# A change to a kernel

A Trainium2 kernel in Tile. Each change is traced through the code before it is run; then its result is given, and at the end why.

## The inputs

From the reference program:

~~~python
kernel_name = 'mk_gnn_ffn_d4_gnn_r16_f70b1a'
~~~

The reference program's inputs, by name, type and shape:

~~~text
x: float32 [3125, 256]
src: int32 [103125]
dst: int32 [103125]
edge_attr_64: float32 [103125, 64]
edge_type_8: int32 [103125]
edge_weight: float32 [103125]
node_type_4: int32 [3125]
L0_gnn_w: float32 [256, 256]
L0_gnn_b: float32 [256]
L0_ffn_sW1: float32 [256, 256]
L0_ffn_sb1: float32 [256]
L0_ffn_sW2: float32 [256, 128]
L0_ffn_sb2: float32 [128]
L0_ffn_sW3: float32 [128, 256]
L0_ffn_sb3: float32 [256]
L0_ffn_eW1: float32 [4, 256, 128]
L0_ffn_eb1: float32 [4, 128]
L0_ffn_eW2: float32 [4, 128, 64]
L0_ffn_eb2: float32 [4, 64]
L0_ffn_eW3: float32 [4, 64, 256]
L0_ffn_eb3: float32 [4, 256]
L0_ffn_gW: float32 [256, 4]
L0_ffn_gb: float32 [4]
L1_gnn_k_linears: float32 [4, 256, 256]
L1_gnn_q_linears: float32 [4, 256, 256]
L1_gnn_v_linears: float32 [4, 256, 256]
L1_gnn_a_linears: float32 [4, 256, 256]
L1_gnn_relation_att: float32 [8, 4, 64, 64]
L1_gnn_relation_msg: float32 [8, 4, 64, 64]
L1_gnn_relation_pri: float32 [8, 4]
L1_gnn_skip: float32 [4]
L1_ffn_gamma: float32 [256]
L1_ffn_beta: float32 [256]
L1_ffn_Wr: float32 [256, 8]
L1_ffn_br: float32 [8]
L1_ffn_W1: float32 [8, 256, 512]
L1_ffn_b1: float32 [8, 512]
L1_ffn_W2: float32 [8, 512, 256]
L1_ffn_b2: float32 [8, 256]
L2_gnn_Wq: float32 [256, 256]
L2_gnn_Wk: float32 [256, 256]
L2_gnn_Wv: float32 [256, 256]
L2_gnn_W1: float32 [64, 256]
L2_gnn_b1: float32 [256]
L2_gnn_W2: float32 [256, 8]
L2_gnn_b2: float32 [8]
L2_gnn_Wo: float32 [256, 256]
L2_gnn_bo: float32 [256]
L2_ffn_Wr: float32 [256, 8]
L2_ffn_br: float32 [8]
L2_ffn_ln_g: float32 [8, 256]
L2_ffn_ln_b: float32 [8, 256]
L2_ffn_W1: float32 [8, 256, 1024]
L2_ffn_b1: float32 [8, 1024]
L2_ffn_W2: float32 [8, 1024, 256]
L2_ffn_b2: float32 [8, 256]
L3_gnn_W: float32 [256, 256]
L3_gnn_a_src: float32 [256]
L3_gnn_a_dst: float32 [256]
L3_gnn_bias: float32 [256]
L3_ffn_Wr: float32 [256, 8]
L3_ffn_br: float32 [8]
L3_ffn_W1: float32 [8, 256, 256]
L3_ffn_b1: float32 [8, 256]
L3_ffn_g1: float32 [8, 256]
L3_ffn_be1: float32 [8, 256]
L3_ffn_m1: float32 [8, 256]
L3_ffn_v1: float32 [8, 256]
L3_ffn_W2: float32 [8, 256, 256]
L3_ffn_b2: float32 [8, 256]
L3_ffn_g2: float32 [8, 256]
L3_ffn_be2: float32 [8, 256]
L3_ffn_m2: float32 [8, 256]
L3_ffn_v2: float32 [8, 256]
L3_ffn_Wo: float32 [8, 256, 256]
L3_ffn_bo: float32 [8, 256]
~~~

## The kernel

This version passes the check below. Parts that the changes do not touch are left out, as marked.

~~~python
from contextlib import ExitStack
import concourse.bass as bass
import concourse.tile as tile
from concourse import mybir
from concourse.masks import make_identity
F = mybir.dt.float32
I32 = mybir.dt.int32
U32 = mybir.dt.uint32
AF = mybir.ActivationFunctionType
OP = mybir.AluOpType
AX = mybir.AxisListType
BF = mybir.dt.bfloat16
PSUM = bass.MemoryType.PSUM
DRAM = bass.MemoryType.DRAM
P = 128
N, NT = 3125, 25
NP = NT * P
E, ET = 103125, 808
EP = ET * P
C = 8
NCH = ET // C
D = 256
GROUPS = [list(range(t, min(t + 4, NT))) for t in range(0, NT, 4)]
SUM_TABLES = 4
SOFTMAX_TABLES = 8
BIG = 1e30
SKIPPED = 1 << 20
CAPS = [
    67, 44, 42, 40, 39, 38, 37, 36, 36, 35, 34, 34, 33, 33, 32, 31, 31, 30, 30, 29, 28, 27, 26, 25, 22,
]
OFFS = [sum(CAPS[:i]) for i in range(NT)]
KS = sum(CAPS)
KMAX = 44
CH = 4
STEP = 2048
BATCHES = [*(range(i, i + 5) for i in range(0, 20, 5)), range(20, 23), range(23, NT)]
# ... lines 37 to 40 left out
class Net:
    def __init__(self, ctx, tc, a, out):
        self.tc, self.nc, self.a, self.out = tc, tc.nc, a, out
        nc = self.nc
        keep = self.keep = ctx.enter_context(tc.tile_pool(name="keep", bufs=1))
        self.x = keep.tile([P, NT, D], F, name="x")
        self.ident = keep.tile([P, P], F, name="ident")
        make_identity(nc, self.ident)
        self.before = keep.tile([P, P], F, name="before")
# ... lines 50 to 59 left out
        self.row_et = keep.tile([P, KS], I32, name="row_et")
        self.row_src = keep.tile([P, KS], I32, name="row_src")
        self.weight = keep.tile([P, KS], F, name="weight")
        dram = ctx.enter_context(tc.tile_pool(name="keep_d", bufs=1, space=DRAM))
# ... lines 64 to 120 left out
    def layernorm(self, pool, src, name, out=None):
# ... lines 122 to 182 left out
    def groups_transposed(self, pool, psum, z, name, scale=None, shift=None):
# ... lines 184 to 220 left out
        nc.vector.tensor_reduce(m, s, axis=AX.X, op=OP.max)
# ... lines 222 to 225 left out
        nc.vector.tensor_reduce(m, s, axis=AX.X, op=OP.add)
        nc.vector.reciprocal(m, m)
        nc.vector.tensor_tensor(s, s, m.unsqueeze(2).to_broadcast([P, nt, n_out]), op=OP.mult)
# ... lines 229 to 231 left out
        at = pool.tile([P, nt, 8], U32, name="top_i")
# ... lines 233 to 253 left out
    def by_places(self, pool, places, w):
        nc, nt, parts = self.nc, w.shape[2], []
        for k in range(2):
# ... lines 257 to 260 left out
            parts.append(h)
        nc.vector.tensor_tensor(parts[0], parts[0], parts[1], op=OP.add)
        return parts[0]
    def top2_weights(self, pool, v):
        return self.by_places(pool, *self.top2(pool, v))
    def gather(self, pool, name, table, index):
        t = pool.tile([P, table.shape[1]], F, name=name)
        self.nc.gpsimd.indirect_dma_start(
            out=t, out_offset=None, in_=table,
            in_offset=bass.IndirectOffsetOnAxis(ap=index, axis=0),
# ... lines 271 to 278 left out
    def repeated(self, pool, rows, col_f, ch):
        nc = self.nc
        cnt = pool.tile([P, C], F, name="rep_cnt")
        for c in range(C):
            scr = pool.tile([P, P], F, name="rep_scr")
            nc.vector.scalar_tensor_tensor(
                scr, rows[:, c * P : (c + 1) * P], col_f[:, ch * C + c : ch * C + c + 1],
                self.before, op0=OP.is_equal, op1=OP.mult, accum_out=cnt[:, c : c + 1],
# ... lines 287 to 291 left out
        rows = self.edge_rows(pool, "dst", ch)
        rep = self.repeated(pool, rows, self.dst_f, ch)
        self.nc.vector.scalar_tensor_tensor(
            self.first_dst[:, cs], rep, float(SKIPPED), self.dst_f[:, cs], op0=OP.mult, op1=OP.add
        )
    def counting(self, pool):
        iota = pool.tile([P, P], F, name="iota")
        self.nc.gpsimd.iota(
            iota, pattern=[[1, P]], base=0, channel_multiplier=0,
# ... lines 301 to 307 stand in the diff
        w_col = sp.tile([P, ET], F, name="deg_w")
        nc.sync.dma_start(w_col, self.a["w_col"])
        part_i = sp.tile([P, 2, ET], I32, name="part_i")
        nc.vector.tensor_scalar(
            part_i[:, 0, :], src_i, 7, None, op0=OP.logical_shift_right
        )
        nc.vector.tensor_scalar(
            part_i[:, 1, :], src_i, P - 1, None, op0=OP.bitwise_and
        )
# ... lines 317 to 328 stand in the diff
            lo = wp.tile([P, C, P], F, name="lo")
            nc.vector.tensor_tensor(
                lo, iota.unsqueeze(1).to_broadcast([P, C, P]),
                part[:, 1, cs].unsqueeze(2).to_broadcast([P, C, P]), op=OP.is_equal,
            )
            nc.vector.tensor_tensor(
                hi, iota[:, :NT].unsqueeze(1).to_broadcast([P, C, NT]),
                part[:, 0, cs].unsqueeze(2).to_broadcast([P, C, NT]), op=OP.is_equal,
            )
            nc.vector.tensor_tensor(
                hi, hi, w_col[:, cs].unsqueeze(2).to_broadcast([P, C, NT]), op=OP.mult
# ... lines 340 to 348 left out
        nc.tensor.transpose(deg_p, deg_t, self.ident[:NT, :NT])
        pos = sp.tile([P, NT], F, name="deg_pos")
        nc.vector.tensor_scalar(pos, deg_p, 0.0, None, op0=OP.is_gt)
        nc.vector.tensor_scalar(dinv, deg_p, 1e-34, None, op0=OP.max)
        nc.scalar.activation(dinv, dinv, AF.Sqrt)
        nc.vector.reciprocal(dinv, dinv)
        nc.vector.tensor_tensor(dinv, dinv, pos, op=OP.mult)
    def gnn0_any(self):
        nc, tc, a = self.nc, self.tc, self.a
        with ExitStack() as ctx:
            self.load_edges(ctx.enter_context(tc.tile_pool(name="g0_edges", bufs=1)))
            pool = ctx.enter_context(tc.tile_pool(name="g0", bufs=1))
            dram = ctx.enter_context(tc.tile_pool(name="g0_dram", bufs=1, space=DRAM))
            table = dram.tile([NP, D], F, name="g0_table")
            sums = [dram.tile([NP + P, D], F, name=f"g0_sum{k}") for k in range(SUM_TABLES)]
            w_col = pool.tile([P, ET], F, name="w_col")
            nc.sync.dma_start(w_col, a["w_col"])
            b_all = self.row_of_all(pool, a["L0_gnn_b"], "g0_b")
            dinv = pool.tile([P, NT], F, name="dinv")
            spare = pool.tile([P, 1], F, name="spare")
            nc.gpsimd.iota(
# ... lines 370 to 398 left out
            with ExitStack() as sub:
                wp = sub.enter_context(tc.tile_pool(name="g0_w", bufs=8))
                psum = sub.enter_context(tc.tile_pool(name="g0_q", bufs=4, space=PSUM))
                for ch in range(NCH):
# ... lines 403 to 412 left out
                    for c in range(C):
                        t = ch * C + c
                        msg = self.gather(wp, "msg", table, self.dst_i[:, t : t + 1])
                        same = wp.tile([P, P], F, name="same")
# ... lines 417 to 424 left out
                        nc.gpsimd.indirect_dma_start(
                            out=sums[t % SUM_TABLES],
                            out_offset=bass.IndirectOffsetOnAxis(ap=to[:, c : c + 1], axis=0),
                            in_=u, in_offset=None, compute_op=OP.add,
                        )
            with ExitStack() as sub:
                wp = sub.enter_context(tc.tile_pool(name="g0_f", bufs=2))
                for g in GROUPS:
                    n = len(g)
                    parts = []
# ... lines 435 to 465 left out
    def edge_softmax(self, heads, q, q_idx, kv, kv_idx, tables, scale=None, more=None):
        nc, tc = self.nc, self.tc
        hd = D // heads
        width = heads * (hd + 1)
        with ExitStack() as sub:
# ... lines 471 to 473 left out
            extra = more(sub) if more else None
            for ch in range(NCH):
                rows = self.edge_rows(wp, "dst", ch)
                add = extra(ch) if extra else None
                for c in range(C):
# ... lines 479 to 481 left out
                    same = wp.tile([P, P], F, name="same")
# ... lines 483 to 497 left out
                    most = wp.tile([P, heads], F, name="most")
# ... lines 499 to 527 left out
                    av = acc[:, :width].rearrange("p (h d) -> p h d", h=heads)
# ... lines 529 to 533 left out
                    nc.gpsimd.indirect_dma_start(
                        out=tables[t % SOFTMAX_TABLES],
                        out_offset=bass.IndirectOffsetOnAxis(
# ... lines 537 to 542 left out
        rows = pool.tile([P, 4, SOFTMAX_TABLES, width], F, name="joined")
# ... lines 544 to 549 left out
    def join_softmax(self, pool, tables, heads, g):
        nc, n, hd = self.nc, len(g), D // heads
        width, kt = heads * (hd + 1), SOFTMAX_TABLES
        rows = self.load_rows(pool, tables, g, width + heads)
        most = pool.tile([P, 4, heads], F, name="j_most")[:, :n, :]
# ... lines 555 to 573 left out
        den = most
        nc.vector.tensor_scalar(den, v[:, :, :, hd], 1e-20, None, op0=OP.max)
        nc.vector.reciprocal(den, den)
        agg = pool.tile([P, 4, D], F, name="j_agg")[:, :n, :]
# ... lines 578 to 731 left out
    def gnn1_any(self):
        nc, tc, a = self.nc, self.tc, self.a
        heads, hd, n_rel = 4, 64, 8
        width = heads * (hd + 1)
        with ExitStack() as ctx:
            pool = ctx.enter_context(tc.tile_pool(name="g1", bufs=1))
            dram = ctx.enter_context(tc.tile_pool(name="g1_dram", bufs=1, space=DRAM))
# ... lines 739 to 896 left out
        wp = ctx.enter_context(tc.tile_pool(name=name + "_hw", bufs=2))
        psum = ctx.enter_context(tc.tile_pool(name=name + "_hp", bufs=2, space=PSUM))
# ... lines 899 to 924 left out
        both = pool.tile([P, NT, 8], F, name="sl_both")
        nc.vector.tensor_tensor(both, places[0], places[1], op=OP.add)
# ... lines 927 to 954 left out
        tiles = pool.tile([P, 8, 1], F, name="sl_t")
# ... lines 956 to 958 left out
        nc.vector.tensor_tensor(base, ends, tiles, op=OP.subtract)
        at = pool.tile([P, NT, 8], F, name="sl_at")
        nc.vector.tensor_tensor(at, upto, total, op=OP.subtract)
# ... lines 962 to 984 left out
        nc.vector.tensor_reduce(number, own, axis=AX.X, op=OP.add)
# ... lines 986 to 995 left out
        rows = pool.tile([P, SLOTS], I32, name="sl_rows")
        nc.vector.tensor_scalar(rows, number, float(P), lane, op0=OP.mult, op1=OP.add)
# ... lines 998 to 1001 left out
        with self.tc.tile_pool(name=name + "_x", bufs=1) as xp:
# ... lines 1003 to 1013 left out
    def chosen_experts(self, ctx, name, hidden, z, scale, shift, logits):
# ... lines 1015 to 1017 left out
        dram = ctx.enter_context(tc.tile_pool(name=name + "_cd", bufs=1, space=DRAM))
        result_d = dram.tile([SLOTS * SLOT, D], F, name="result_d")
        places, w = self.top2(pool, logits)
        with tc.tile_pool(name=name + "_cs", bufs=1, space=PSUM) as psum:
# ... lines 1022 to 1038 left out
        wp = ctx.enter_context(tc.tile_pool(name=name + "_cw", bufs=2))
# ... lines 1040 to 1155 left out
    def gnn2_any(self):
        nc, tc, a = self.nc, self.tc, self.a
        heads, hd = 8, 32
        width = heads * (hd + 1)
        with ExitStack() as ctx:
            pool = ctx.enter_context(tc.tile_pool(name="g2", bufs=1))
            dram = ctx.enter_context(tc.tile_pool(name="g2_dram", bufs=1, space=DRAM))
# ... lines 1163 to 1281 left out
    def gnn3_any(self):
        nc, tc, a = self.nc, self.tc, self.a
        kt = SOFTMAX_TABLES
        with ExitStack() as ctx:
            pool = ctx.enter_context(tc.tile_pool(name="g3", bufs=1))
            dram = ctx.enter_context(tc.tile_pool(name="g3_dram", bufs=1, space=DRAM))
# ... lines 1288 to 1344 left out
                        most = wp.tile([P, 1], F, name="most")
# ... lines 1346 to 1358 left out
                        same = wp.tile([P, P], F, name="same")
# ... lines 1360 to 1478 left out
    def plan(self):
        nc, tc, a = self.nc, self.tc, self.a
        with ExitStack() as ctx:
# ... lines 1482 to 1493 left out
            w_col = pool.tile([P, ET], F, name="w_col")
# ... lines 1495 to 1512 left out
            iota = self.counting(pool)
# ... lines 1514 to 1550 left out
            for t0 in range(0, NT, 5):
# ... lines 1552 to 1561 left out
                for t in range(t0, t0 + 5):
                    at = pool.tile([P, P], I32, name=f"dst_at{t}")
                    nc.gpsimd.indirect_dma_start(
                        out=at, out_offset=None, in_=dst_rows,
                        in_offset=bass.IndirectOffsetOnAxis(ap=tiles_i[:, t : t + 1], axis=0),
# ... lines 1567 to 1590 left out
            top = CAPS[0] + 1
# ... lines 1592 to 1692 left out
            for t0 in range(0, ET, P):
                n, sr = min(P, ET - t0), src_at[:, t0 // P, :]
                both = pool.tile([P, P, 2], F, name="both", bufs=2)
# ... lines 1696 to 1698 left out
                nc.vector.scalar_tensor_tensor(
                    both[:n, :, 0], sr[:n], 8.0, ps[:n, 0], op0=OP.mult, op1=OP.add
                )
                nc.scalar.copy(both[:n, :, 1], ps[:n, 1])
                nc.scalar.dma_start(
                    self.edge_d[t0 * P : (t0 + n) * P].rearrange("(t p) o -> t (p o)", p=P),
                    both[:n].rearrange("t p o -> t (p o)"),
                )
    def edge_scores(self, ctx):
        nc, tc, a, heads = self.nc, self.tc, self.a, 8
        pool = ctx.enter_context(tc.tile_pool(name="sc", bufs=1))
        wp = ctx.enter_context(tc.tile_pool(name="sc_w", bufs=2))
# ... lines 1711 to 1723 left out
        def steps():
            for e0 in range(0, EP, STEP):
                pairs = min(STEP, EP - e0) // 1024
# ... lines 1727 to 1735 left out
                for i in range(pairs):
                    h = wp.tile([P, 2, 2, 512], F, name="eh")
                    for f in range(2):
                        ps = ps_h.tile([P, 2, 512], F, name="ph")
                        for s in range(2):
                            half = slice(s * 64, (s + 1) * 64)
                            self.mm(
# ... lines 1743 to 1750 stand in the diff
                rows = 32 * runs
                for f in range(2):
                    for k in range(runs):
                        nc.tensor.matmul(
                            ps[32 * k : 32 * (k + 1)], w2[:, f, :], hs[k // 2][:, f, k % 2, :],
                            start=f == 0, stop=f == 1,
# ... lines 1757 to 1759 left out
                yield
                ps = ps_s.tile([P, 512], F, name="psc").rearrange("p (c n) -> p c n", c=4)
                for c in range(4):
                    nc.tensor.transpose(
                        ps[:, c, :rows], sc[:rows].rearrange("h (p c) -> h c p", c=4)[:, c, :],
                        self.ident[:rows, :rows],
                    )
                by_edge = wp.tile([P, 4, 4, heads], F, name="by_edge")
                nc.scalar.copy(
# ... lines 1769 to 1777 left out
                yield
        return steps()
    def into_order(self):
        for t in range(NT):
            self.nc.gpsimd.indirect_dma_start(
                out=self.x[:, t, :], out_offset=None, in_=self.x_d,
                in_offset=bass.IndirectOffsetOnAxis(ap=self.order_i[:, t : t + 1], axis=0),
            )
    def out_of_order(self):
        for t in range(NT):
            self.nc.gpsimd.indirect_dma_start(
                out=self.out,
                out_offset=bass.IndirectOffsetOnAxis(ap=self.order_i[:, t : t + 1], axis=0),
                in_=self.x[:, t, :], in_offset=None, bounds_check=N - 1, oob_is_err=False,
            )
    def to_table(self, table, rows, t):
        self.nc.gpsimd.indirect_dma_start(
            out=table,
            out_offset=bass.IndirectOffsetOnAxis(ap=self.order_i[:, t : t + 1], axis=0),
            in_=rows, in_offset=None,
        )
    def masks(self, pool):
        nc = self.nc
        col = pool.tile([P, CAPS[0]], F, name="col_no")
        nc.gpsimd.iota(
            col, pattern=[[1, CAPS[0]]], base=0, channel_multiplier=0,
# ... lines 1804 to 1806 left out
        for t, k in enumerate(CAPS):
            nc.vector.tensor_scalar(
                m[:, OFFS[t] : OFFS[t] + k], col[:, :k], self.count[:, t : t + 1], -BIG,
# ... lines 1810 to 1813 left out
    def parts():
        for t, k in enumerate(CAPS):
            n = -(-k // KMAX)
            size = -(-k // n)
            for i in range(n):
                k0 = i * size
                yield t, k0, min(size, k - k0), i == 0, i == n - 1
    def gnn0_ordered(self):
        nc, tc, a = self.nc, self.tc, self.a
        with ExitStack() as ctx:
            pool = ctx.enter_context(tc.tile_pool(name="o0", bufs=1))
            dram = ctx.enter_context(tc.tile_pool(name="o0_dram", bufs=1, space=DRAM))
            table = dram.tile([NP, D], F, name="o0_table")
# ... lines 1827 to 1830 left out
            dinv = pool.tile([P, NT], F, name="dinv")
            col = pool.tile([P, CAPS[0]], F, name="col_no")
            nc.gpsimd.iota(
                col, pattern=[[1, CAPS[0]]], base=0, channel_multiplier=0,
                allow_small_or_imprecise_dtypes=True,
            )
            row_at = pool.tile([P, 1], F, name="row_at")
            nc.gpsimd.iota(
                row_at, pattern=[[0, 1]], base=0, channel_multiplier=NP,
# ... lines 1840 to 1846 stand in the diff
                    cs = slice(OFFS[t], OFFS[t] + k)
                    got = mp.tile([P, CAPS[0], 2], F, name="got", bufs=5)
                    nc.gpsimd.indirect_dma_start(
                        out=got[:, :k, :].rearrange("p k o -> p (k o)"), out_offset=None,
                        in_=self.edge_d,
                        in_offset=bass.IndirectOffsetOnAxis(
                            ap=self.start_i[:, t : t + 1], axis=0
                        ),
                    )
                    nc.vector.tensor_copy(self.row_et[:, cs], got[:, :k, 0])
                    nc.vector.tensor_copy(self.weight[:, cs], got[:, :k, 1])
                    nc.vector.tensor_scalar(
                        self.row_src[:, cs], self.row_et[:, cs], 3, None,
                        op0=OP.logical_shift_right,
                    )
            def merge(batch):
                for t in batch:
                    k = CAPS[t]
                    cs = slice(OFFS[t], OFFS[t] + k)
# ... lines 1866 to 1869 left out
                    far = mp.tile([P, CAPS[0]], F, name="far", bufs=2)[:, :k]
                    nc.vector.tensor_scalar(
                        far, col[:, :k], count, float(SKIPPED), op0=OP.is_ge, op1=OP.mult
                    )
                    nc.vector.scalar_tensor_tensor(
                        place[:, cs], self.row_src[:, cs], row_at, far, op0=OP.add, op1=OP.add
# ... lines 1876 to 1896 stand in the diff
            def spread(columns):
                for t, k in columns:
                    at = OFFS[t] + k
                    nc.gpsimd.indirect_dma_start(
                        out=dense[t], out_offset=bass.IndirectOffsetOnAxis(
                            ap=place[:, at : at + 1], axis=0
                        ),
                        in_=pair[:, at, :], in_offset=None,
# ... lines 1905 to 1907 left out
            def rows_of(tiles):
                for t in tiles:
                    h_own[t] = self.gather(hp, "h_own", table, self.order_i[:, t : t + 1])
            phases = [*BATCHES[:-2], [*BATCHES[-2], *BATCHES[-1]]]
            h_own = {}
            def in_turn(p):
                if p < len(phases) - 1:
                    return [(t, k) for k in range(CAPS[phases[p][0]]) for t in phases[p] if k < CAPS[t]]
                cols = []
                slow = [(t, k) for k in range(CAPS[BATCHES[-1][0]]) for t in BATCHES[-1] if k < CAPS[t]]
                for k in range(CAPS[BATCHES[-2][0]]):
                    cols += [(t, k) for t in BATCHES[-2] if k < CAPS[t]] + slow[:1]
                    slow = slow[1:]
                return cols + slow
            def prepare(tiles, p):
                merge(tiles)
                if p < len(phases):
                    at, k = OFFS[tiles[-1]], CAPS[tiles[-1]]
# ... lines 1926 to 1939 left out
            iota = self.counting(pool)
            ctx.enter_context(tc.manual_schedule(engines={mybir.EngineType.Pool}))
            with ExitStack() as sub:
# ... lines 1943 to 1951 left out
                with ExitStack() as inner:
# ... lines 1953 to 1956 left out
                    nc.tensor.transpose(ps[:NT, 0, :P], self.type_f, self.ident)
                    type_t = ip.tile([NT, P], F, name="type_t")
                    nc.scalar.copy(type_t, ps[:NT, 0, :P])
                    nc.sync.dma_start(self.type_d.rearrange("(t p) -> t p", p=P), type_t)
                    mv, rs = self.moments(ip, self.x)
                    for g in GROUPS:
# ... lines 1963 to 1966 left out
                        nc.scalar.copy(zt[:, :, :n], ps[:, :, :n])
                        ps = psum.tile([P, 2, 512], F, name="tp")
                        ps = ps.rearrange("p a (b d) -> p (a b) d", d=D)
                        for j, t in enumerate(g):
                            cols = slice(j * P, (j + 1) * P)
# ... lines 1972 to 1978 stand in the diff
                    )
                nc.sync.dma_start(table.rearrange("(t p) d -> p t d", p=P), h)
                rows_of(phases[0])
                prepare(phases[1], 2)
            ap = ctx.enter_context(tc.tile_pool(name="o0_a", bufs=1))
# ... lines 1984 to 1987 left out
            def products(batch):
                first, last = batch is BATCHES[0], batch is BATCHES[-1]
                for fifth in FIFTHS:
                    n0, n = fifth[0] * P, len(fifth) * P
                    rows = []
                    for t in batch:
# ... lines 1994 to 1998 left out
                        rows.append(r)
                        number = np_.tile([P, n], BF, name="number")
                        nc.scalar.copy(number, r[:, :, 1])
# ... lines 2002 to 2004 left out
                    for b in fifth:
# ... lines 2006 to 2008 left out
                        if first:
                            nc.scalar.copy(acc[:, b, :], ps)
                        else:
                            nc.vector.tensor_tensor(acc[:, b, :], acc[:, b, :], ps, op=OP.add)
                        if last:
                            nc.vector.scalar_tensor_tensor(
                                acc[:, b, :], acc[:, b, :], dinv[:, b : b + 1], b_all,
# ... lines 2016 to 2026 left out
            for p in range(len(phases)):
                if p + 1 < len(phases):
                    run(p + 1, in_turn(p + 1))
                if p + 2 < len(phases):
                    prepare(phases[p + 2], p + 3)
                if p < len(phases) - 1:
                    products(BATCHES[p])
                else:
# ... lines 2035 to 2054 stand in the diff
                if t < NT:
                    q = wp.tile([P, D], F, name="q")
                    nc.sync.dma_start(q, q_d[t * P : (t + 1) * P])
                    q_ps = psu.tile([P, D], F, name="q_ps", bufs=2)
# ... lines 2059 to 2068 stand in the diff
                nonlocal held
                t, k0, k, first, final = part
                yield
                agg = wp.tile([P, D], F, name="agg", bufs=3)
                nc.scalar.copy(agg, u[:, 0, :])
                yield
                nc.vector.tensor_tensor(agg, agg, u[:, 1, :], op=OP.add)
                unread.remove(part)
                if not final:
                    held = (agg, most, den)
                    return
                if not first:
                    h_agg, h_most, h_den = held
                    top = wp.tile([P, heads], F, name="top")
                    nc.vector.tensor_tensor(top, most, h_most, op=OP.max)
                    for m, d, g in ((most, den, agg), (h_most, h_den, h_agg)):
                        nc.vector.tensor_tensor(m, m, top, op=OP.subtract)
                        nc.scalar.activation(m, m, AF.Exp)
                        nc.vector.tensor_tensor(d, d, m, op=OP.mult)
                        gv = g.rearrange("p (h d) -> p h d", h=heads)
                        nc.vector.tensor_tensor(
                            gv, gv, m.unsqueeze(2).to_broadcast([P, heads, hd]), op=OP.mult
                        )
                    nc.vector.tensor_tensor(den, den, h_den, op=OP.add)
                    nc.vector.tensor_tensor(agg, agg, h_agg, op=OP.add)
                nc.vector.tensor_scalar(den, den, 1e-20, None, op0=OP.max)
                nc.vector.reciprocal(den, den)
                av = agg.rearrange("p (h d) -> p h d", h=heads)
                nc.vector.tensor_tensor(
                    av, av, den.unsqueeze(2).to_broadcast([P, heads, hd]), op=OP.mult
                )
                yield
                yield from post(t, agg)
            def step_behind():
                while behind:
                    if next(behind[0], behind) is behind:
                        behind.pop(0)
                        continue
                    return
            def sum_up():
                while sums:
                    sums.pop(0)()
            def weighed(part, chunks, e, most):
                t, k0, k, first, final = part
                while unread:
                    sum_up()
                    step_behind()
                unread.append(part)
                den = wp.tile([P, heads], F, name="den", bufs=3)
                nc.vector.tensor_reduce(den, e, axis=AX.X, op=OP.add)
# ... lines 2119 to 2134 stand in the diff
                for _ in range(n):
                    while weigh and next(weigh[0], weigh) is weigh:
                        weigh.pop(0)
            load_q(0)
            for part in self.parts():
                t, k0, k, first, final = part
                q_ps = qs[t]
                s = wp.tile([P, heads, KMAX], F, name="s")
                chunks = []
                pace = 2 if k <= 9 * CH else 3
                for c0 in range(0, k, CH):
                    n = min(CH, k - c0)
                    kv = kvp.tile([P, CH, 2 * D], F, name="kv")
                    for c in range(n):
                        at = OFFS[t] + k0 + c0 + c
                        nc.gpsimd.indirect_dma_start(
                            out=kv[:, c, :], out_offset=None, in_=table,
                            in_offset=bass.IndirectOffsetOnAxis(ap=rows[:, at : at + 1], axis=0),
# ... lines 2153 to 2162 stand in the diff
                        kv[:, :n, :D], kv[:, :n, :D],
                        q_ps.unsqueeze(1).to_broadcast([P, n, D]), op=OP.mult,
                    )
                    nc.vector.tensor_reduce(
                        s[:, :, c0 : c0 + n].rearrange("p h c -> p c h"),
                        kv[:, :n, :D].rearrange("p c (h d) -> p c h d", h=heads),
                        axis=AX.X, op=OP.add,
                    )
                    step_weigh(pace)
                    chunks.append((c0, n, kv))
                while weigh:
                    step_weigh(1)
                sk = s[:, :, :k]
                nc.vector.tensor_tensor(sk, sk, extra(t, k0, k), op=OP.add)
                most = wp.tile([P, heads], F, name="most", bufs=3)
                nc.vector.tensor_reduce(most, sk, axis=AX.X, op=OP.max)
                nc.vector.tensor_scalar(most, most, -0.1 * BIG, None, op0=OP.max)
                nc.vector.tensor_tensor(
                    sk, sk, most.unsqueeze(2).to_broadcast([P, heads, k]), op=OP.subtract
                )
                e = psu.tile([P, 512], F, name="e")[:, : heads * k]
                e = e.rearrange("p (h c) -> p h c", h=heads)
                nc.scalar.activation(e, sk, AF.Exp)
                weigh.append(weighed(part, chunks, e, most))
            while weigh:
# ... lines 2188 to 2190 left out
            while behind:
                step_behind()
    def turned_tile(self, psum, wp, rows):
        ps = psum.tile([P, 2, D], F, name="o").rearrange("p a d -> p (a d)")
        ps = ps[:, :D].rearrange("p (c n) -> p c n", c=2)
        for c in range(2):
            self.nc.tensor.transpose(ps[:, c, :], rows[:, c * P : (c + 1) * P], self.ident)
        sb = wp.tile([P, 2, P], F, name="tt_sb")
        self.nc.scalar.copy(sb, ps)
        return sb
    def gnn1_weights(self, pool):
        nc, tc, a = self.nc, self.tc, self.a
        heads, hd, n_rel = 4, 64, 8
        with ExitStack() as ctx:
            dram = ctx.enter_context(tc.tile_pool(name="o1_att", bufs=1, space=DRAM))
# ... lines 2206 to 2209 left out
            wv = self.typed_weights(pool, a["L1_gnn_v_linears"], "wv")
# ... lines 2211 to 2243 left out
    def gnn1_tables(self, dram):
        nc, tc = self.nc, self.tc
        heads, hd, n_rel = 4, 64, 8
        kv_tab = self.kv_tab = dram.tile([NP * n_rel, 2 * D], F, name="o1_kv")
        kv_nodes = kv_tab.rearrange("(n r) d -> n (r d)", r=n_rel)
        q_d = self.q_d = dram.tile([NP, D], F, name="o1_q")
        with ExitStack() as sub:
# ... lines 2251 to 2255 left out
            wq, wk, wv, msg, att_k = (self.g1[k] for k in ("wq", "wk", "wv", "msg", "att_k"))
            def wide():
                return psum.tile([P, 2, 512], F, name="wide")
            for g in GROUPS:
# ... lines 2260 to 2298 left out
                for j, t in enumerate(g):
                    cols = slice(j * P, (j + 1) * P)
                    kvr = wp.tile([P, n_rel, 2 * D], F, name="kv_rows")
                    for o, w, to in ((kT, att_k, 0), (vT, msg, D)):
                        for c in range(2):
# ... lines 2304 to 2311 left out
                            ps = ps.rearrange("p s (r e) -> p s r e", e=hd)
                            if to:
                                nc.vector.tensor_copy(rows, ps)
                            else:
                                nc.scalar.copy(rows, ps)
                    self.to_table(kv_nodes, kvr.rearrange("p r d -> p (r d)"), t)
                nc.sync.dma_start(
                    q_d[g[0] * P : (g[0] + len(g)) * P].rearrange("(t p) d -> p t d", p=P),
                    q_rows[:, : len(g), :],
                )
    def gnn1_attend(self):
        nc, tc, a = self.nc, self.tc, self.a
        heads = 4
        with ExitStack() as ctx:
# ... lines 2326 to 2330 left out
            for ty in range(4):
                nc.vector.tensor_scalar(
                    gate[:, ty, :], self.type_f, float(ty), skip[:, ty : ty + 1],
                    op0=OP.is_equal, op1=OP.mult,
                )
            with ExitStack() as sub:
# ... lines 2337 to 2341 left out
                    nc.sync.dma_start(
                        wa[:, :, ty, :],
                        a["L1_gnn_a_linears"][ty].rearrange("(c p) m -> p c m", p=P),
                    )
                def extra(t, k0, k):
                    at = OFFS[t] + k0
# ... lines 2348 to 2364 stand in the diff
            at = heads * OFFS[t]
            nc.gpsimd.indirect_dma_start(
                out=self.scores[:, at : at + heads * k], out_offset=None, in_=self.score_d,
                in_offset=bass.IndirectOffsetOnAxis(ap=self.start_i[:, t : t + 1], axis=0),
            )
    def gnn2_ordered(self):
        nc, tc, a = self.nc, self.tc, self.a
        heads, hd = 8, 32
        with ExitStack() as ctx:
            pool = ctx.enter_context(tc.tile_pool(name="o2", bufs=1))
            dram = ctx.enter_context(tc.tile_pool(name="o2_dram", bufs=1, space=DRAM))
            kv_tab = dram.tile([NP, 2 * D], F, name="o2_kv")
            q_d = dram.tile([NP, D], F, name="o2_q")
            with ExitStack() as sub:
# ... lines 2379 to 2382 left out
                for t, k in enumerate(CAPS):
                    v = self.scores[:, heads * OFFS[t] : heads * (OFFS[t] + k)]
                    v = v.rearrange("p (k h) -> p k h", h=heads)
                    nc.vector.tensor_tensor(
                        v, v,
                        mask[:, OFFS[t] : OFFS[t] + k].unsqueeze(2).to_broadcast([P, k, heads]),
# ... lines 2389 to 2398 left out
                for g, zt in zip(GROUPS, zT):
                    n = len(g)
                    q_rows = wp.tile([P, 4, D], F, name="q_rows")
                    for j, t in enumerate(g):
# ... lines 2403 to 2405 left out
                        nc.scalar.activation(q_rows[:, j, :], ps, AF.Copy, scale=hd**-0.5)
                        kv = wp.tile([P, 2 * D], F, name="kv_rows", bufs=3)
                        ps = psum.tile([P, 2 * D], F, name="hkv")
                        self.mm(ps, [(zt[:, c, cols], wkv[:, c, :, :]) for c in range(2)])
                        nc.scalar.copy(kv, ps)
                        self.to_table(kv_tab, kv, t)
                    nc.sync.dma_start(
                        q_d[g[0] * P : (g[0] + n) * P].rearrange("(t p) d -> p t d", p=P),
                        q_rows[:, :n, :],
                    )
            with ExitStack() as sub:
# ... lines 2417 to 2421 left out
                def extra(t, k0, k):
                    v = self.scores[:, heads * OFFS[t] : heads * (OFFS[t] + CAPS[t])]
                    return v.rearrange("p (k h) -> p h k", h=heads)[:, :, k0 : k0 + k]
                def post(t, agg):
                    at = self.turned_tile(psum, wp, agg)
                    yield
                    po = psum.tile([P, 2, D], F, name="o")[:, 0, :]
                    self.mm(
                        po, [(self.ones, bo)] + [(at[:, c, :], wo[:, c, :]) for c in range(2)]
# ... lines 2431 to 2437 stand in the diff
            pool = ctx.enter_context(tc.tile_pool(name="o3", bufs=1))
            dram = ctx.enter_context(tc.tile_pool(name="o3_dram", bufs=1, space=DRAM))
            h_tab = dram.tile([NP, D + 1], F, name="o3_h")
            own_d = dram.tile([NP, D], F, name="o3_own")
            zd = dram.tile([NP, D], F, name="o3_z")
# ... lines 2443 to 2447 left out
            with ExitStack() as sub:
# ... lines 2449 to 2457 left out
                for g, zt in zip(GROUPS, zT):
                    for j, t in enumerate(g):
# ... lines 2460 to 2464 left out
                        nc.scalar.copy(hs[:, :D], ps)
# ... lines 2466 to 2475 left out
                nc.tensor.transpose(ps, hs_all[:, :, D], self.ident)
# ... lines 2477 to 2490 left out
            psu = ctx.enter_context(tc.tile_pool(name="o3_u", bufs=2, space=PSUM))
            late = []
            for t in range(NT):
# ... lines 2494 to 2502 left out
                most = wp.tile([P, 5], F, name="most")
# ... lines 2504 to 2506 left out
                m, b1, b5, p_own, den = (most[:, i : i + 1] for i in range(5))
# ... lines 2508 to 2540 left out
                def sums(t=t, u=u, zt=zt, h_own=h_own, den=den, p_own=p_own):
# ... lines 2542 to 2547 left out
                    nc.vector.scalar_tensor_tensor(
                        acc, acc, den, bias, op0=OP.mult, op1=OP.add
# ... lines 2550 to 2558 left out
    def store(self):
# ... lines 2560 to 2562 left out
        with tc.If(ordered > 0) as cmp:
            with tc.tile_pool(name="o1_dram", bufs=1, space=DRAM) as dram:
# ... lines 2565 to 2572 left out
            with tc.tile_pool(name="scores", bufs=1) as sp:
                self.scores = sp.tile([P, 8 * KS], F, name="scores")
# ... lines 2575 to 2589 left out
                with tc.tile_pool(name="first", bufs=2) as fp:
# ... lines 2591 to 2605 left out
def laid_out(inputs):
# ... lines 2607 to 2612 left out
    src, dst = edges(a.pop("src"), NP - 1), edges(a.pop("dst"), NP - 1)
# ... lines 2614 to 2661 left out
~~~

## The check

Each version is built for the chip and then run in the instruction-level simulator with its race detector on. The run must end, and the outputs must be finite and agree with the reference within bounds. A version can fail by a data race, a semaphore race, a deadlock, NaN or inf, wrong values, a read of memory that it has not written, or a refusal by the build. The simulator fills memory that was never written with NaN and refuses most reads of bytes that still belong to an earlier tile. Tile gives a tile its slot at its first write; tiles of one tag take their slots in the order in which the code first writes them, while other ready work may be reordered; a deadlock over slots is found when the kernel is built.

## Change 1, to the kernel above

~~~diff
--- before.py
+++ after.py
@@ -301,7 +301,7 @@
             allow_small_or_imprecise_dtypes=True,
         )
         return iota
-    def degrees(self, sp, psum, dinv, wp, iota, apart=False):
+    def degrees(self, sp, psum, dinv, wp, iota):
         nc = self.nc
         src_i = sp.tile([P, ET], I32, name="deg_src")
         nc.sync.dma_start(src_i, self.a["src_col"])
@@ -317,12 +317,6 @@
         part = sp.tile([P, 2, ET], F, name="part")
         nc.vector.tensor_copy(part, part_i)
         deg_ps = psum.tile([NT, P], F, name="deg", bufs=1)
-        if apart:
-            count_ps = psum.tile([P, P], F, name="deg_i", bufs=1)
-            nc.scalar.copy(count_ps, iota)
-            w_ps = psum.tile([P, ET], F, name="deg_w", bufs=1)
-            nc.scalar.copy(w_ps, w_col)
-            iota, w_col = count_ps, w_ps
         for ch in range(NCH):
             cs = slice(ch * C, (ch + 1) * C)
             hi = wp.tile([P, C, NT], F, name="hi")
@@ -1743,8 +1737,6 @@
                                 ps[:, s, :], [(w1[half, f * P : (f + 1) * P], ef[half, i, :])]
                             )
                         nc.scalar.activation(h[:, f], ps, AF.Relu, bias=b1[:, f, :])
-                        if f == 0:
-                            yield
                     hs.append(h)
                     yield
                 ps = ps_s.tile([P, 512], F, name="psc")
@@ -1840,7 +1832,6 @@
                 allow_small_or_imprecise_dtypes=True,
             )
             mp = ctx.enter_context(tc.tile_pool(name="o0_m", bufs=1))
-            pm = ctx.enter_context(tc.tile_pool(name="o0_pm", bufs=1, space=PSUM))
             def fetch(batch):
                 for t in batch:
                     k = CAPS[t]
@@ -1876,21 +1867,18 @@
                     )
                     src = mp.tile([P, CAPS[0]], F, name="src_k", bufs=2)[:, :k]
                     nc.vector.tensor_tensor(src, self.row_src[:, cs], far, op=OP.add)
-                    both = pm.tile([P, 2, CAPS[0]], F, name="both")[:, :, :k]
-                    nc.scalar.copy(both[:, 0, :], src)
-                    nc.scalar.copy(both[:, 1, :], w)
                     for i0 in range(0, k, CAPS[0] // 2 + 1):
                         n = min(CAPS[0] // 2 + 1, k - i0)
                         eq = mp.tile([P, (CAPS[0] // 2 + 1) * CAPS[0]], F, name="eq")[:, : n * k]
                         eq = eq.rearrange("p (i j) -> p i j", j=k)
                         nc.vector.tensor_tensor(
                             eq, src[:, i0 : i0 + n].unsqueeze(2).to_broadcast([P, n, k]),
-                            both[:, 0, :].unsqueeze(1).to_broadcast([P, n, k]), op=OP.is_equal,
+                            src.unsqueeze(1).to_broadcast([P, n, k]), op=OP.is_equal,
                         )
                         to = pair[:, OFFS[t] + i0 : OFFS[t] + i0 + n, :]
                         nc.vector.tensor_reduce(to[:, :, 1], eq, axis=AX.X, op=OP.add)
                         nc.vector.tensor_tensor(
-                            eq, eq, both[:, 1, :].unsqueeze(1).to_broadcast([P, n, k]), op=OP.mult
+                            eq, eq, w.unsqueeze(1).to_broadcast([P, n, k]), op=OP.mult
                         )
                         nc.vector.tensor_reduce(to[:, :, 0], eq, axis=AX.X, op=OP.add)
             idle = pool.tile([P, 64], F, name="idle")
@@ -1972,7 +1960,7 @@
                             self.mm(ps[:, j, :], [(zt[:, c, cols], w[:, c, :]) for c in range(2)])
                         nc.scalar.copy(h[:, g[0] : g[0] + len(g), :], ps[:, : len(g), :])
                 psum = sub.enter_context(tc.tile_pool(name="o0_p", bufs=1, space=PSUM))
-                self.degrees(sp, psum, dinv, wp, iota, True)
+                self.degrees(sp, psum, dinv, wp, iota)
                 for t in range(NT):
                     nc.vector.tensor_scalar(
                         h[:, t, :], h[:, t, :], dinv[:, t : t + 1], None, op0=OP.mult
@@ -2035,20 +2023,114 @@
                     products(BATCHES[-2])
                     products(BATCHES[-1])
             self.clear_slots()
-    def attend(self, heads, q_d, table, rows, extra, post, beside=iter(()), n_beside=0):
+    def attend(self, heads, q_d, table, rows, extra, post, beside=iter(())):
+        nc, tc = self.nc, self.tc
+        hd = D // heads
+        with ExitStack() as sub:
+            kvp = sub.enter_context(tc.tile_pool(name="at_kv", bufs=11))
+            vp = sub.enter_context(tc.tile_pool(name="at_v", bufs=6))
+            wp = sub.enter_context(tc.tile_pool(name="at_w", bufs=2))
+            psu = sub.enter_context(tc.tile_pool(name="at_u", bufs=1, space=PSUM))
+            held = None
+            for t, k0, k, first, final in self.parts():
+                if first:
+                    q = wp.tile([P, D], F, name="q")
+                    nc.sync.dma_start(q, q_d[t * P : (t + 1) * P])
+                    q_ps = psu.tile([P, D], F, name="q_ps", bufs=2)
+                    nc.scalar.copy(q_ps, q)
+                s = wp.tile([P, heads, KMAX], F, name="s")
+                chunks = []
+                for c0 in range(0, k, CH):
+                    n = min(CH, k - c0)
+                    kv = kvp.tile([P, CH, 2 * D], F, name="kv")
+                    for c in range(n):
+                        at = OFFS[t] + k0 + c0 + c
+                        nc.gpsimd.indirect_dma_start(
+                            out=kv[:, c, :], out_offset=None, in_=table,
+                            in_offset=bass.IndirectOffsetOnAxis(ap=rows[:, at : at + 1], axis=0),
+                        )
+                    next(beside, None)
+                    nc.vector.tensor_tensor(
+                        kv[:, :n, :D], kv[:, :n, :D],
+                        q_ps.unsqueeze(1).to_broadcast([P, n, D]), op=OP.mult,
+                    )
+                    nc.vector.tensor_reduce(
+                        s[:, :, c0 : c0 + n].rearrange("p h c -> p c h"),
+                        kv[:, :n, :D].rearrange("p c (h d) -> p c h d", h=heads),
+                        axis=AX.X, op=OP.add,
+                    )
+                    chunks.append((c0, n, kv))
+                sk = s[:, :, :k]
+                nc.vector.tensor_tensor(sk, sk, extra(t, k0, k), op=OP.add)
+                most = wp.tile([P, heads], F, name="most")
+                nc.vector.tensor_reduce(most, sk, axis=AX.X, op=OP.max)
+                nc.vector.tensor_scalar(most, most, -0.1 * BIG, None, op0=OP.max)
+                nc.vector.tensor_tensor(
+                    sk, sk, most.unsqueeze(2).to_broadcast([P, heads, k]), op=OP.subtract
+                )
+                e = psu.tile([P, 512], F, name="e")[:, : heads * k]
+                e = e.rearrange("p (h c) -> p h c", h=heads)
+                nc.scalar.activation(e, sk, AF.Exp)
+                den = wp.tile([P, heads], F, name="den")
+                nc.vector.tensor_reduce(den, e, axis=AX.X, op=OP.add)
+                u = psu.tile([P, 2, D], F, name="u")
+                for c0, n, kv in chunks:
+                    v = kv[:, :n, D:].rearrange("p c (h d) -> p c h d", h=heads)
+                    wv = vp.tile([P, CH, D], F, name="wv")
+                    nc.vector.tensor_tensor(
+                        wv[:, :n, :].rearrange("p c (h d) -> p c h d", h=heads), v,
+                        e[:, :, c0 : c0 + n].rearrange("p h c -> p c h").unsqueeze(3).to_broadcast(
+                            [P, n, heads, hd]
+                        ),
+                        op=OP.mult,
+                    )
+                    if n % 2:
+                        nc.vector.memset(wv[:, n, :], 0.0)
+                    for c in range(0, n, 2):
+                        nc.tensor.matmul(
+                            u, self.ident, wv[:, c : c + 2, :],
+                            start=c0 == 0 and c == 0, stop=c0 + c + 2 >= k,
+                        )
+                agg = wp.tile([P, D], F, name="agg")
+                nc.scalar.copy(agg, u[:, 0, :])
+                nc.vector.tensor_tensor(agg, agg, u[:, 1, :], op=OP.add)
+                if not final:
+                    held = (agg, most, den)
+                    continue
+                av = agg.rearrange("p (h d) -> p h d", h=heads)
+                if not first:
+                    h_agg, h_most, h_den = held
+                    top = wp.tile([P, heads], F, name="top")
+                    nc.vector.tensor_tensor(top, most, h_most, op=OP.max)
+                    for m, d, g in ((most, den, agg), (h_most, h_den, h_agg)):
+                        nc.vector.tensor_tensor(m, m, top, op=OP.subtract)
+                        nc.scalar.activation(m, m, AF.Exp)
+                        nc.vector.tensor_tensor(d, d, m, op=OP.mult)
+                        gv = g.rearrange("p (h d) -> p h d", h=heads)
+                        nc.vector.tensor_tensor(
+                            gv, gv, m.unsqueeze(2).to_broadcast([P, heads, hd]), op=OP.mult
+                        )
+                    nc.vector.tensor_tensor(den, den, h_den, op=OP.add)
+                    nc.vector.tensor_tensor(agg, agg, h_agg, op=OP.add)
+                nc.vector.tensor_scalar(den, den, 1e-20, None, op0=OP.max)
+                nc.vector.reciprocal(den, den)
+                nc.vector.tensor_tensor(
+                    av, av, den.unsqueeze(2).to_broadcast([P, heads, hd]), op=OP.mult
+                )
+                post(t, agg)
+    def attend_in_order(self, heads, q_d, table, rows, extra, post):
         nc, tc = self.nc, self.tc
         hd = D // heads
         E = mybir.EngineType
         with ExitStack() as sub:
-            kvp = sub.enter_context(tc.tile_pool(name="at_kv", bufs=13))
+            kvp = sub.enter_context(tc.tile_pool(name="at_kv", bufs=12))
+            vp = sub.enter_context(tc.tile_pool(name="at_v", bufs=6))
             wp = sub.enter_context(tc.tile_pool(name="at_w", bufs=2))
             psu = sub.enter_context(tc.tile_pool(name="at_u", bufs=1, space=PSUM))
             sub.enter_context(
                 tc.manual_schedule(engines={E.Pool, E.DVE, E.PE, E.Activation})
             )
             weigh, sums, behind, unread = [], [], [], []
-            n_chunks = sum(-(-k // CH) for _, _, k, _, _ in self.parts())
-            at_chunk = given = 0
             held = None
             qs = {}
             def load_q(t):
@@ -2059,10 +2141,10 @@
                     nc.scalar.copy(q_ps, q)
                     qs[t] = q_ps
             def add_up(chunks, u, k):
-                for c0, n, kv in chunks:
+                for c0, n, wv in chunks:
                     for c in range(0, n, 2):
                         nc.tensor.matmul(
-                            u, self.ident, kv[:, c : c + 2, D:],
+                            u, self.ident, wv[:, c : c + 2, :],
                             start=c0 == 0 and c == 0, stop=c0 + c + 2 >= k,
                         )
             def finish(part, u, most, den):
@@ -2119,16 +2201,17 @@
                 u = psu.tile([P, 2, D], F, name="u")
                 for c0, n, kv in chunks:
                     v = kv[:, :n, D:].rearrange("p c (h d) -> p c h d", h=heads)
+                    wv = vp.tile([P, CH, D], F, name="wv")
                     nc.vector.tensor_tensor(
-                        v, v,
+                        wv[:, :n, :].rearrange("p c (h d) -> p c h d", h=heads), v,
                         e[:, :, c0 : c0 + n].rearrange("p h c -> p c h").unsqueeze(3).to_broadcast(
                             [P, n, heads, hd]
                         ),
                         op=OP.mult,
                     )
                     if n % 2:
-                        nc.vector.memset(kv[:, n, D:], 0.0)
-                    sums.append(lambda c=(c0, n, kv): add_up([c], u, k))
+                        nc.vector.memset(wv[:, n, :], 0.0)
+                    sums.append(lambda c=(c0, n, wv): add_up([c], u, k))
                     yield
                 behind.append(finish(part, u, most, den))
             def step_weigh(n):
@@ -2153,10 +2236,6 @@
                         )
                     step_behind()
                     sum_up()
-                    at_chunk += 1
-                    while given * n_chunks < at_chunk * n_beside:
-                        given += 1
-                        next(beside, None)
                     if c0 == CH and final:
                         load_q(t + 1)
                     nc.vector.tensor_tensor(
@@ -2348,17 +2427,15 @@
                     return mask[:, at : at + k].unsqueeze(1).to_broadcast([P, heads, k])
                 def post(t, agg):
                     at = self.turned_tile(psum, wp, agg)
-                    yield
                     for ty in range(0, 4, 2):
                         po = psum.tile([P, 2, D], F, name="o")
                         self.mm(po, [(at[:, c, :], wa[:, c, ty : ty + 2, :]) for c in range(2)])
-                        yield
                         for i in range(2):
                             self.add_weighted(t, po[:, i, :], gate[:, ty + i, t : t + 1])
-                self.attend(
-                    heads, self.q_d, self.kv_tab, self.row_et, extra, post,
-                    self.edge_scores(sub), 2 * EP // 1024 + 2 * -(-EP // STEP),
-                )
+                scores = self.edge_scores(sub)
+                self.attend(heads, self.q_d, self.kv_tab, self.row_et, extra, post, scores)
+                for _ in scores:
+                    pass
     def scores_by_node(self):
         nc, heads = self.nc, 8
         for t, k in enumerate(CAPS):
@@ -2431,7 +2508,7 @@
                     )
                     yield
                     nc.vector.tensor_tensor(self.x[:, t, :], self.x[:, t, :], po, op=OP.add)
-                self.attend(heads, q_d, kv_tab, self.row_src, extra, post)
+                self.attend_in_order(heads, q_d, kv_tab, self.row_src, extra, post)
     def gnn3_ordered(self):
         nc, tc, a = self.nc, self.tc, self.a
         with ExitStack() as ctx:
~~~

### Trace

1. Inventory.
   - `degrees` loses `apart`, and with it the PSUM copies `deg_i` and `deg_w`.
   - `edge_scores` loses one `yield` per pair.
   - `gnn0_ordered` loses pool `o0_pm` and PSUM tile `both`; `src` and `w` are read from SBUF.
   - The `degrees` call drops `True`.
   - A new `attend` uses the automatic schedule: tags `kv` (11), `wv` (6), `wp` tags (2), PSUM `q_ps` (2), `e`, `u`.
   - The old body becomes `attend_in_order`: `kv` 13 to 12, new `wv` (6), no `beside` pacing.
   - `add_up` and `weighed` use `wv`.
   - The gnn1 `post` loses its yields, and its caller drains `scores`. gnn2 calls `attend_in_order`.

2. `degrees`. Does each operand still have a writer? `iota` comes from `counting(pool)` and `w_col` from `nc.sync.dma_start(w_col, self.a["w_col"])`, with shapes [P,P] and [P,ET]. The slices `iota[:, :NT]` and `w_col[:, cs]` have the shapes the PSUM copies had. VectorE may read both from SBUF. No `apart` use remains in the printed lines. Closed.

3. `merge`. For t=0, k=67: i0=0 has n=34, i0=34 has n=33. `eq` is [P,34,67] in a tile of 34*67 elements. The inputs are `src[:, i0:i0+n]` broadcast over j and `src` broadcast over i; both are [P,n,67] and start at partition 0. `src` is written by the add just above. `w` was the source of the removed [P,k] copy, so its shape fits; its definition is in lines left out. The second `tensor_tensor` works in place on `eq` with identical patterns. Removing a reader on ScalarE leaves no bare wait, as Tile derives them. The values match the copied ones.

4. `edge_scores`. Could fewer yields lose work? The body around the yield is unchanged, `next(beside, None)` tolerates the end, and `for _ in scores: pass` runs the remainder. Its pools are entered in gnn1's `sub`, outside the pools of `attend`, so they still live during the drain. Per step two `eh` tiles are held in two slots until the second-layer matmuls, which precede the next step's `eh` writes in code order. Closed.

5. `attend`, kv slots. Parts: k=67 gives n=2, size=34, so parts of 34 and 33 (9 chunks each); t=1 has k=44 and 11 chunks; the last has k=22 and 6 chunks. Can one part need more than 11 `kv` before a release? The maximum is exactly 11. All are filled before the weighing loop, whose multiply is the last reader of each. The next part's first gather waits for chunk 0's multiply, which does not depend on that gather. No cycle.

6. `attend`, wv slots and accumulation. The seventh `wv` waits for the matmuls of the first. Those need only `wv`, `ident` and a free `u`, which the previous part's two `agg` reads release. For k=33 the last chunk has c0=32, n=1: `wv[:, 1, :]` is zeroed, the pair 0:2 is read, and stop holds at 34>=33. For k=34, c0=32, n=2, stop is 34>=34. For k=22, c0=20, n=2. Start occurs once, at c0=0 and c=0. `u` is 2*256*4 = 2048 bytes, one bank, so no other group's start clears it. Unwritten `wv` elements 2 and 3 are not read when n is 1 or 2.

7. `attend`, held values. Are two slots enough for `agg`, `most` and `den`? Only t=0 is split. Part 0 takes one slot of each and part 1 the other; the merge reads both sets before the next part's tiles wait. `top` is a separate tag. `q_ps` for t=0 is kept through part 1, with two slots. At k=44 with 4 heads, `e` is 176 columns. `av` is taken before the merge but is a view of the same tile, and the dependencies follow the tile. The running maximum and denominator formulas are those of the old `finish`.

8. The kind of `post`. The new `attend` calls `post(t, agg)` directly, so a generator there would silently do nothing. The gnn1 version has both yields removed and its printed body has none. In gnn2 `post` keeps its yields and is reached through `yield from post(t, agg)`. The pairing is right.

9. `attend_in_order`, kv slots. Engines follow code order, so here a gather would hang if the weighing multiply that releases its slot stands behind the DVE multiply that reads the gathered tile. After t=1's 11 chunks, t=2 (k=42, pace 3) writes its first `kv` in slot 12. `step_weigh(3)` then frees three before the second gather. Live at trip i is at most 11-3i+i+1, so 12 at i=0 and 10 at i=1. For pace 2 the previous part has at most 10 chunks (k=37 before k=36), giving 11 at i=0. Closed.

10. `attend_in_order`, wv slots. Could DVE need a `wv` whose matmuls are not yet issued? `sum_up()` runs before every `step_weigh(pace)`, so at most three are pending at the end of a step, below six. A part of 11 chunks at pace 3 is used up within four trips. The last pair, 7 chunks then 6 trips at pace 2, also finishes. The tail for k=22 has 6 chunks; even without `sum_up` between them they fit six slots, and lines 2188 to 2190 are left out. `weighed` first empties `sums` while `unread` holds. Does `finish` read `u` before the last matmul? Its first resume stops at `yield`, and `sum_up()` follows before the next resume. Closed. The loss of `kv` as matmul operand also ends the late PE read of kv, so release after the multiply is true.

11. Space. `kv` is 4*512*4 = 8192 bytes and `wv` 4096. gnn1: 90112+24576 = 114688 against 106496, growth of 8192 less about 1 KiB from `agg`. gnn2: 98304+24576 = 122880, growth 16384. KS=859, so `scores` is 27488, `x` 25600 and the three row tiles 10308. With about 10 KiB of `wp` and small weights gnn2 comes near 201 KB of about 212,800 bytes. gnn1 with `wa`, mask and the `sc_w` tiles comes near 204 KB. Several keep tiles and sc pool lines are left out, so the total is not exact; nothing printed overflows. PSUM in attention is unchanged at `q_ps` 2, `e` 1, `u` 1.

12. Names. `at_chunk`, `given`, `n_chunks` and `n_beside` vanish together with all uses. `E` and `held` remain in `attend_in_order`; `nonlocal held` still has its binding.

13. Weighing. The riskiest access is the new `wv` ring under the fixed engine orders, closed by `sum_up()` ahead of each `step_weigh(pace)`. The residual risk is space in unseen pools. The forecast is that the version passes.

Verdict before the run: it passes the check (chance of passing: 84 in 100).

### Result

The version passed the check.

## Why change 1 passed

A near version deadlocked:

~~~text
DeadlockException: Deadlock detected!
Tile kv_21666 (needed by I-21669, InstDMACopy from kernel.py::2233) is waiting for a slot of tag 'kv' (without tag= or offset=, a tile's tag is its name) of pool 'at_kv' (bufs=11); all of that tag's slots are held by kv_21422, kv_21446, kv_21477, kv_21505, kv_21525, kv_21540, kv_21557, kv_21588, kv_21608, kv_21627, kv_21643.
Tile q_22385 (needed by I-22386, InstDMACopy from kernel.py::2139) is waiting for a slot of tag 'q' (without tag= or offset=, a tile's tag is its name) of pool 'at_w' (bufs=2); all of that tag's slots are held by q_21943, q_22167.
[cut]
~~~

From that version to this one:

~~~diff
--- before.py
+++ after.py
@@ -2124,5 +2124,5 @@
         E = mybir.EngineType
         with ExitStack() as sub:
-            kvp = sub.enter_context(tc.tile_pool(name="at_kv", bufs=11))
+            kvp = sub.enter_context(tc.tile_pool(name="at_kv", bufs=12))
             vp = sub.enter_context(tc.tile_pool(name="at_v", bufs=6))
             wp = sub.enter_context(tc.tile_pool(name="at_w", bufs=2))
~~~

The tightest place is the `kv` ring of `attend_in_order`. `tc.manual_schedule` keeps Pool, DVE, PE and Activation in code order. With `CH = 4`, the parts of k=44 and k=42 have 11 chunks each, and all 11 `kv` tiles wait for the weighing multiply in `weighed`. The next part first gathers its own `kv`, then issues the DVE multiply by `q_ps`, and only then calls `step_weigh(pace)`. So that gather needs a twelfth slot: `kvp = sub.enter_context(tc.tile_pool(name="at_kv", bufs=12))`. After it, pace 3 frees three tiles per trip, so the second trip holds 10.

The near version has `bufs=11` on this one line. Its message shows `kv_21666` waiting while eleven `kv` tiles hold every slot. The gather waits for a release by a weighing multiply, and that multiply stands behind a DVE multiply that reads the gathered tile. The message does not name this pair of instructions; it follows from the code order. The waiting `q_22385` is likely a consequence.

The automatically scheduled `attend` also has 11 `kv` slots and is safe: it reaches each part's weighing before the next part's gathers. The deciding rule comes from code order under `manual_schedule`; the message confirms it.

On a chip. No chip run of this version is shown, and a pass in the simulator leaves that open.

The trace in hindsight. The forecast was right. Step 9 decided it: "Live at trip i is at most 11-3i+i+1" gives 12 at i=0 and 10 at i=1, exactly the twelve slots, and the near version with eleven deadlocks. The pace 2 case recounts too: k=37 has 10 chunks, so 11 are live in the first trip of k=36. Step 13 gave the `wv` ring as the riskiest access, though `kv` has no spare slot at its peak. The result settles the space doubt of step 11, whose totals rested partly on left-out lines, and the tail doubt of step 10, which touched left-out lines. The definition of `w` in step 3 was also left out.

To carry over. When a ring of tiles is resized under a manual engine order, count the tiles still unreleased from the previous part plus those first written before the first releasing instruction in code order. Here that is 11 + 1.
